# A change to a kernel

A Trainium2 kernel in Tile for eight cores. Each change is traced through the code before it is run; then its result is given, and at the end why.

## The inputs

From the reference program:

~~~python
kernel_name = 'mk_macaron_d1_jaxref_r4_6d1dfb'
~~~

The reference program's inputs, by name, type and shape, before any split over the cores:

~~~text
L0_attn_x: bfloat16 [4, 1024, 256]
L0_attn_proj_w: bfloat16 [2, 256, 1024]
L0_attn_proj_b: bfloat16 [2, 1024]
L0_attn_reto_w: bfloat16 [2, 256, 256]
L0_attn_reto_b: bfloat16 [2, 256]
L0_attn_ln1_g: bfloat16 [2, 256]
L0_attn_ln1_b: bfloat16 [2, 256]
L0_attn_ln2_g: bfloat16 [2, 256]
L0_attn_ln2_b: bfloat16 [2, 256]
L0_attn_ffn1_w: bfloat16 [2, 256, 1024]
L0_attn_ffn1_b: bfloat16 [2, 1024]
L0_attn_ffn2_w: bfloat16 [2, 1024, 256]
L0_attn_ffn2_b: bfloat16 [2, 256]
L0_attn_lnf_g: bfloat16 [256]
L0_attn_lnf_b: bfloat16 [256]
L0_ffn_router_w: bfloat16 [256, 16]
L0_ffn_router_bias: bfloat16 [16]
L0_ffn_expert_gate_w: bfloat16 [15, 256, 128]
L0_ffn_expert_up_w: bfloat16 [15, 256, 128]
L0_ffn_expert_down_w: bfloat16 [15, 128, 256]
L0_ffn_conv_w: bfloat16 [128, 256, 3]
L0_ffn_shared_up_w: bfloat16 [256, 128]
L0_ffn_shared_down_w: bfloat16 [128, 256]
~~~

## The kernel

This version passes the check below.

~~~python
import numpy as np
import concourse.bass as bass
import concourse.tile as tile
from concourse import mybir
from concourse.libnrt import PhysicalAddress, get_dma_mask_from_physical, logical_to_physical_core_id
F32 = mybir.dt.float32
BF = mybir.dt.bfloat16
F16 = mybir.dt.float16
ACT = mybir.ActivationFunctionType
ALU = mybir.AluOpType
AX = mybir.AxisListType
EPS = 1e-5
NE = 15
T = 256
NB = 3
DVE_EVERY = 2
AHEAD = 200
GROUP = [list(range(8))]
def input_shard_spec():
    return {"L0_attn_x": (("core_a", "core_b"), None, None)}
def _consts():
    head = np.arange(256) // 16
    gam = 1.0 - 2.0 ** (-5.0 - head.astype(np.float64))
    n = np.arange(T)
    def chan(a):
        return a.reshape(2, 128, -1).transpose(1, 0, 2).reshape(128, -1)
    gq = chan(gam[:, None] ** (n[None, :] - 128.0))
    gk = chan(gam[:, None] ** (128.0 - n[None, :]))
    g = np.concatenate([gq, gk], 1).astype(np.float32)
    p = np.arange(128)
    blk = (p[:, None] // 16 == p[None, :] // 16).astype(np.float64)
    pm = ((p[:, None] % 32) // 16 == (np.arange(32)[None, :] // 16)).astype(np.float64)
    ev = ((p // 16) % 2 == 0).astype(np.float64)[:, None]
    f = np.concatenate([ev, 1 - ev, pm, blk], 1).astype(np.float32)
    sel = np.zeros((16, NE, 128))
    for e in range(NE):
        sel[e, e, :] = 1.0
    sel = sel.reshape(16, NE * 128).astype(np.float16)
    r = np.zeros((2, 128, 12), np.float32)
    g256 = chan((gam ** 256)[:, None])
    for par in range(2):
        r[par, :, 0:2] = g256 if par else 0.0
        r[par, :, 2:4] = g256 ** 3 if par else g256
        r[par, :, 4:6] = g256 ** 2
        r[par, :, 6:8] = g256 if par else 0.0
        r[par, :, 8] = par
        r[par, :, 9] = 1 - par
        r[par, :, 10] = par
        r[par, :, 11] = 1.0
        r[par, 0:2, 11] = par
    return g, f, sel, r.reshape(2 * 128, 12)
def kernel(tc, ins, outs):
    nc = tc.nc
    g_np, f_np, s_np, r_np = _consts()
    g_d = nc.inline_tensor(g_np, name="c_g")
    f_d = nc.inline_tensor(f_np, name="c_f")
    s_d = nc.inline_tensor(s_np, name="c_s")
    r_d = nc.inline_tensor(r_np, name="c_r")
    x_d = ins["L0_attn_x"][0]
    out = outs[0]
    with (
        tc.sbuf_pool(name="const", bufs=1) as cp,
        tc.sbuf_pool(name="wts", bufs=1) as wp,
        tc.sbuf_pool(name="act", bufs=1) as ap,
        tc.sbuf_pool(name="work", bufs=3) as wk,
        tc.sbuf_pool(name="small", bufs=3) as sm,
        tc.psum_pool(name="ps", bufs=4) as ps,
    ):
        body = tc.block(name="body", schedule_with_timeline_sim=True)
        body.__enter__()
        vpid = nc.vector.partition_id()
        partner = (vpid // 2) * 2 + (1 - vpid % 2)
        dum = cp.tile([1, 2], F32, name="dum")
        nc.vector.memset(dum[:], 0.0)
        nc.scalar.activation(dum[:], dum[:], ACT.Silu)
        xb = [ap.tile([128, 2, 256], BF, name=f"xb{s}") for s in range(2)]
        xq = ap.tile([128, 2, 2, 256], BF, name="xq", tag="gathered1_B")
        nc.sync.dma_start(xq[:], x_d[0:2 * T, :].rearrange("(q t p) d -> p q t d", p=128, t=2))
        cf = cp.tile([128, f_np.shape[1]], F32, name="cf")
        nhalf = cp.tile([128, 4], F32, name="nhalf")[:]
        nc.gpsimd.memset(nhalf, -0.5)
        def on_diagonal(dt, name, op=ALU.is_equal):
            t = cp.tile([128, 128], dt, name=name)
            nc.gpsimd.memset(t[:], 1.0)
            nc.gpsimd.affine_select(t[:], t[:], pattern=[[1, 128]], compare_op=op, fill=0.0, base=0, channel_multiplier=-1)
            return t[:]
        ident32 = on_diagonal(F32, "ident32")
        ident = on_diagonal(F16, "ident")
        par = nc.sync.partition_id() % 2
        rw = wp.tile([128, 2, 16], BF, name="rw")
        nc.scalar.dma_start(rw[:], ins["L0_ffn_router_w"][:, :].rearrange("(p j) e -> p j e", j=2))
        xh = ap.tile([4, 256], BF, name="xh")
        nc.vector.tensor_copy(xb[0][:], xq[:, bass.ds(vpid % 2, 1), :, :].rearrange("p q t d -> p (q t) d"))
        nc.scalar.dma_start(xh[0:2, :], x_d[T - 2:T, :])
        gw = wp.tile([128, NE, 2, 128], BF, name="gw")
        uw = wp.tile([128, NE, 2, 128], BF, name="uw")
        dw = wp.tile([128, NE, 256], BF, name="dw")
        def load_experts(e0, e1):
            es = slice(e0, e1)
            nc.sync.dma_start(gw[:, es], ins["L0_ffn_expert_gate_w"][es].rearrange("e (p j) i -> p e j i", j=2))
            nc.sync.dma_start(uw[:, es], ins["L0_ffn_expert_up_w"][es].rearrange("e (p j) i -> p e j i", j=2))
            nc.sync.dma_start(dw[:, es], ins["L0_ffn_expert_down_w"][es].rearrange("e i h -> i e h"))
        load_experts(0, 2)
        rb = wp.tile([128, 16], BF, name="rb")
        nc.scalar.dma_start(rb[:], ins["L0_ffn_router_bias"][:].partition_broadcast(128))
        sel = cp.tile([16, NE, 128], F16, name="sel")
        nc.scalar.dma_start(sel[:], s_d[:, :].rearrange("p (e m) -> p e m", m=128))
        load_experts(2, 4)
        nc.sync.dma_start(xb[1][:], x_d[bass.ds(par * T + 2 * T, T), :].rearrange("(t p) d -> p t d", p=128))
        nc.sync.dma_start(xh[2:4, :], x_d[bass.ds(par * T + 2 * T - 2, 2), :])
        load_experts(4, 7)
        load_experts(7, 11)
        load_experts(11, 15)
        fac = cp.tile([128, 12], F32, name="fac")
        nc.sync.dma_start(fac[:], r_d[bass.ds(par * 128, 128), :])
        cw = ap.tile([128, 768], BF, name="cw", tag="gathered0_B")
        nc.sync.dma_start(cw[:], ins["L0_ffn_conv_w"][:, :, :].rearrange("i h k -> i (h k)"))
        suw = wp.tile([128, 2, 128], BF, name="suw")
        nc.sync.dma_start(suw[:], ins["L0_ffn_shared_up_w"][:, :].rearrange("(p j) i -> p j i", j=2))
        sdw = wp.tile([128, 256], BF, name="sdw")
        nc.sync.dma_start(sdw[:], ins["L0_ffn_shared_down_w"][:, :])
        ev = cf[:, 0:1]
        od = cf[:, 1:2]
        pmask = cf[:, 2:34]
        blk = cf[:, 34:162]
        vec = cp.tile([52, 128], BF, name="vec")
        row = 0
        vrow = {}
        for nm in ("ln1_g", "ln1_b", "ln2_g", "ln2_b"):
            nc.sync.dma_start(vec[row:row + 4, :], ins["L0_attn_" + nm][:, :].rearrange("l (j p) -> (l j) p", p=128))
            vrow[nm] = row
            row += 4
        for nm in ("proj_b", "ffn1_b"):
            nc.sync.dma_start(vec[row:row + 16, :], ins["L0_attn_" + nm][:, :].rearrange("l (j p) -> (l j) p", p=128))
            vrow[nm] = row
            row += 16
        nvec = row
        gg = cp.tile([128, 2, 2, T], F32, name="gg")
        nc.sync.dma_start(gg[:], g_d[:, :].rearrange("p (a j n) -> p a j n", a=2, j=2))
        nc.sync.dma_start(cf[:], f_d[:, :])
        pw, ow, f1w, f2w = [], [], [], []
        frow = cp.tile([128, 2 * 256], BF, name="frow")
        nc.vector.memset(frow[:], 0.0)
        for l in range(2):
            t = wp.tile([128, 2, 1024], BF, name=f"pw{l}")
            nc.sync.dma_start(t[:], ins["L0_attn_proj_w"][l].rearrange("(j p) n -> p j n", p=128))
            pw.append(t)
            nc.sync.dma_start(frow[0:1, l * 256:l * 256 + 256], ins["L0_attn_proj_b"][l:l + 1, 512:768])
            t = wp.tile([128, 2, 256], BF, name=f"ow{l}")
            nc.sync.dma_start(t[:], ins["L0_attn_reto_w"][l].rearrange("(j p) n -> p j n", p=128))
            ow.append(t)
            t = wp.tile([128, 2, 1024], BF, name=f"f1w{l}")
            nc.sync.dma_start(t[:], ins["L0_attn_ffn1_w"][l].rearrange("(j p) n -> p j n", p=128))
            f1w.append(t)
            t = wp.tile([128, 8, 256], BF, name=f"f2w{l}")
            nc.sync.dma_start(t[:], ins["L0_attn_ffn2_w"][l].rearrange("(j p) n -> p j n", p=128))
            f2w.append(t)
        obias = cp.tile([128, 4, 256], BF, name="obias")
        for l in range(2):
            nc.sync.dma_start(obias[:, 2 * l], ins["L0_attn_reto_b"][l:l + 1, :].rearrange("o d -> (o d)").partition_broadcast(128))
            nc.sync.dma_start(obias[:, 2 * l + 1], ins["L0_attn_ffn2_b"][l:l + 1, :].rearrange("o d -> (o d)").partition_broadcast(128))
        lnf = cp.tile([128, 2, 256], BF, name="lnf")
        nc.sync.dma_start(lnf[:, 0], ins["L0_attn_lnf_g"][:].partition_broadcast(128))
        nc.sync.dma_start(lnf[:, 1], ins["L0_attn_lnf_b"][:].partition_broadcast(128))
        identb = on_diagonal(BF, "identb")
        caus = on_diagonal(F16, "caus", ALU.is_ge)
        ones = cp.tile([128, 128], BF, name="ones")
        nc.vector.memset(ones[:], 0.0)
        nc.vector.memset(ones[0:1, :], 1.0)
        vpads = []
        for s in range(2):
            v = ap.tile([128, 2, 8, 64], F16, name=f"vpad{s}")
            nc.vector.memset(v[:], 0.0)
            vpads.append(v)
        cwT = wp.tile([128, 3, 2, 128], BF, name="cwT")
        vecT = cp.tile([128, nvec], F32, name="vecT")
        hbx = cp.tile([128, 16], F32, name="hbx")
        def prep_conv():
            for k in range(3):
                for j in range(2):
                    pt = ps.tile([128, 8, 128], BF, name="ptc", tag="accB", bufs=1)[:, 0]
                    nc.tensor.transpose(pt, cw[:].rearrange("p (h s) -> p h s", s=6)[:, :, j * 3 + k], identb)
                    nc.scalar.copy(cwT[:, k, j], pt)
        def prep_vec():
            pv0 = ps.tile([128, 1024], BF, name="pv0", tag="accB", bufs=1)[:, 0:nvec]
            nc.tensor.transpose(pv0, vec[:nvec, :], identb[0:nvec, 0:nvec])
            nc.vector.tensor_copy(vecT[:], pv0)
            nc.vector.tensor_scalar(hbx[:], vecT[:, vrow["proj_b"]:vrow["proj_b"] + 16], 0.5, None, op0=ALU.mult)
        def behind(inst, lead):
            tc.add_manual_dep(inst.ins, lead.ins.name, mybir.DependencyInfo(mybir.DependencyClass.NoSync, mybir.DependencyReason.DATA), reason="issue order")
        table = {"now": "silu", "silu": [], "gelu": []}
        def in_turn(kind, inst):
            if kind != table["now"]:
                table["now"] = kind
                table[kind] = []
            other = table["gelu" if kind == "silu" else "silu"]
            for o in other:
                behind(inst, o)
            table[kind].append(inst)
        def col(nm, i):
            return vecT[:, vrow[nm] + i:vrow[nm] + i + 1]
        hb = {}
        tal = {}
        own = {}
        def ahead(f):
            def g(*a, **k):
                with tc.high_priority(offset=AHEAD):
                    return f(*a, **k)
            return g
        class Stream:
            def __init__(self, s):
                self.s = s
                self.n = "AB"[s]
                self.x1 = self.at([128, 2, 256], F32, "x1")
                self.y = self.at([128, 2, 256], F32, "y")
            def at(self, shape, dt, name):
                return ap.tile(shape, dt, name=f"{name}_{self.n}", tag=f"{name}_{self.n}")
            def st(self, shape, dt, name, bufs=2):
                return sm.tile(shape, dt, name=f"{name}_{self.n}", tag=f"{name}_{self.n}", bufs=bufs)
            @ahead
            def stats(self, src, twice=False):
                mv = self.st([128, 2, 2], F32, "mv")
                n = 4 if twice else 2
                rs = self.st([128, 4], F32, "rs")[:, 0:n]
                ve = self.st([128, 4], F32, "ve")[:, 0:n]
                for t in range(2):
                    st = self.st([128, 6], F32, "bst", 4)
                    nc.vector.bn_stats(st[:], src[:, t])
                    nc.vector.bn_aggr(mv[:, t], st[:])
                nc.vector.tensor_scalar(ve[:, 0:2], mv[:, :, 1], EPS, None, op0=ALU.add)
                if twice:
                    nc.vector.tensor_scalar(ve[:, 2:4], mv[:, :, 1], 1.0 + EPS, EPS * EPS, op0=ALU.mult, op1=ALU.add)
                self.last_pow = nc.gpsimd.tensor_tensor(rs, ve, nhalf[:, 0:n], op=ALU.pow)
                return mv, rs
            @ahead
            def normalise(self, dst, src, mv, rs):
                nm = self.st([128, 2], F32, "nm")
                nc.vector.scalar_tensor_tensor(nm[:], mv[:, :, 0], -1.0, rs, op0=ALU.mult, op1=ALU.mult)
                nc.vector.tensor_scalar(dst[:, 0], src[:, 0], mv[:, 0, 0:1], rs[:, 0:1], op0=ALU.subtract, op1=ALU.mult)
                nc.scalar.activation(dst[:, 1], src[:, 1], ACT.Identity, bias=nm[:, 1:2], scale=rs[:, 1:2])
            @ahead
            def to_channels(self, xn, dst, g, b):
                pt = ps.tile([128, 2, 2, T], F16, name="pt", tag="acc" + self.n, bufs=1)
                for t in range(2):
                    for j in range(2):
                        nc.tensor.transpose(pt[:, 0, j, t * 128:(t + 1) * 128], xn[:, t, j * 128:(j + 1) * 128], ident)
                nc.scalar.activation(dst[:, 0], pt[:, 0, 0], ACT.Identity, bias=b(0), scale=g(0))
                nc.vector.tensor_scalar(dst[:, 1], pt[:, 0, 1], g(1), b(1), op0=ALU.mult, op1=ALU.add)
            @ahead
            def moe_in(self, xsrc, first):
                mv, rs = self.stats(xsrc)
                self.xn = xn = self.at([128, 2, 256], F32, "xn")
                if first and self.s == 0:
                    for t in range(2):
                        nc.vector.tensor_scalar(xn[:, t], xsrc[:, t], mv[:, t, 0:1], rs[:, t:t + 1], op0=ALU.subtract, op1=ALU.mult)
                else:
                    self.normalise(xn, xsrc, mv, rs)
                self.xnT = xnT = self.at([128, 2, 2 + T], F16, "xnT")
                self.xnL = xnL = self.at([128, 2, T], BF, "xnL")
                pt = ps.tile([128, 2, T], F32, name="ptf", tag="acc" + self.n, bufs=1)
                for t in range(2):
                    for j in range(2):
                        nc.tensor.transpose(pt[:, j, t * 128:(t + 1) * 128], xn[:, t].rearrange("p (c j) -> p c j", j=2)[:, :, j], ident32)
                nc.scalar.copy(xnT[:, :, 2:2 + T], pt[:])
                nc.vector.tensor_tensor(xnL[:], pt[:], xnT[:, :, 2:2 + T], op=ALU.subtract)
            def halo_send(self):
                hin = self.st([128, 4], F16, "hin", 1)
                nc.gpsimd.tensor_copy(hin[:].rearrange("p (j k) -> p j k", j=2), self.xnT[:, :, T:T + 2])
                hall = self.at([128, 8, 4], F16, "hall")
                with tc.collective(replica_groups=GROUP, shared_outs=[hall[:]], sems=1, stream=self.n) as cc:
                    (rv,) = cc.sems
                    inc = cc.remote_dma_broadcast_einops(hall[:], hin[:], remote_sem=rv, repeat="R p f -> S p R f")
                    cc.wait_inc(rv, inc, acquire=[hall[:]])
                hb[self.s] = hall
            def halo_recv(self):
                dst = self.xnT[:, :, 0:2]
                def slot(k):
                    return hb[k][:, bass.ds(partner, 1), :].rearrange("p r (j k) -> p (r j) k", j=2)
                if self.s == 0:
                    nc.vector.tensor_scalar(dst, slot(0), fac[:, 8:9], None, op0=ALU.mult)
                else:
                    ht = self.st([128, 2, 2], F32, "ht", 1)
                    nc.vector.tensor_scalar(ht[:], slot(0), fac[:, 9:10], None, op0=ALU.mult)
                    nc.vector.scalar_tensor_tensor(dst, slot(1), fac[:, 10:11], ht[:], op0=ALU.mult, op1=ALU.add)
            @ahead
            def router(self):
                lg_ps = ps.tile([128, 16, 2, 16], F32, name="lg_ps", tag="acc" + self.n, bufs=1)[:, 0]
                for t in range(2):
                    for j in range(2):
                        ts = slice(t * 128, (t + 1) * 128)
                        for k, xs in enumerate((self.xnT[:, j, 2 + t * 128:2 + (t + 1) * 128], self.xnL[:, j, ts])):
                            mm = nc.tensor.matmul(lg_ps[:, t], xs, rw[:, j], start=(t + j + k == 0), stop=(j + k == 2), skip_group_check=True)
                            if t + j + k == 0:
                                lead = mm
                            else:
                                behind(mm, lead)
                st = self.st
                lg = st([128, 2, 16], F32, "lg", 1)
                nc.vector.tensor_tensor(lg[:], lg_ps[:], rb[:].unsqueeze(1).to_broadcast([128, 2, 16]), op=ALU.add)
                m8 = st([128, 2, 8], F32, "m8", 1)
                for t in range(2):
                    nc.vector.max(m8[:, t], lg[:, t])
                ex = st([128, 2, 16], F32, "ex", 1)
                nc.vector.tensor_tensor(ex[:], lg[:], m8[:, :, 0:1].to_broadcast([128, 2, 16]), op=ALU.subtract)
                nc.scalar.activation(ex[:], ex[:], ACT.Tanh, scale=0.5)
                dn = st([128, 2, 16], F32, "dn", 1)
                nc.vector.tensor_scalar(dn[:], ex[:], -1.0, 1.0, op0=ALU.mult, op1=ALU.add)
                nc.vector.reciprocal(dn[:], dn[:])
                self.msk = msk = st([128, 2, 16], F32, "msk", 1)
                nc.vector.tensor_tensor(msk[:], lg[:], m8[:, :, 1:2].to_broadcast([128, 2, 16]), op=ALU.is_ge)
                zz = st([128, 2], F32, "zz", 1)
                nc.vector.tensor_reduce(zz[:], dn[:], axis=AX.X, op=ALU.add)
                nc.vector.tensor_scalar(zz[:], zz[:], 8.0, 1e-6, op0=ALU.subtract, op1=ALU.mult)
                nc.vector.scalar_tensor_tensor(msk[:].rearrange("p a b -> p (a b)"), dn[:].rearrange("p a b -> p (a b)"), 0.5, msk[:].rearrange("p a b -> p (a b)"), op0=ALU.subtract, op1=ALU.mult)
                s12 = st([128, 2], F32, "s12", 1)
                nc.vector.tensor_reduce(s12[:], msk[:], axis=AX.X, op=ALU.add)
                nc.vector.tensor_tensor(s12[:], zz[:], s12[:], op=ALU.add)
                nc.vector.reciprocal(s12[:], s12[:])
                nc.vector.tensor_tensor(msk[:], msk[:], s12[:].unsqueeze(2).to_broadcast([128, 2, 16]), op=ALU.mult)
                ct_ps = ps.tile([16, 2, T], F32, name="ct_ps", tag="acc" + self.n, bufs=1)[:, 0]
                for t in range(2):
                    nc.tensor.transpose(ct_ps[:, t * 128:(t + 1) * 128], msk[:, t], ident32)
                self.cT = ct = self.at([16, T], F16, "cT")
                nc.vector.tensor_copy(ct[:], ct_ps)
                if self.pe_bc < 8:
                    dr = tc.dram_tile([16, T], F16, name=f"ctd_{self.n}_{self.first}")
                    nc.sync.dma_start(dr[:], ct[:])
                    self.bc = self.at([128, NE + 1, T], F16, "big")
                    for e0 in range(0, NE, 5):
                        self.last_bc = nc.sync.dma_start(self.bc[:, e0:e0 + 5], dr[e0:e0 + 5, :].rearrange("e n -> (e n)").partition_broadcast(128).rearrange("p (e n) -> p e n", e=5))
            def gate_up(self, q):
                xnT = self.xnT
                gp = ps.tile([128, 2, T], F32, name="gp", tag=self.tag(), bufs=NB)
                up = ps.tile([128, 2, T], F32, name="up", tag=self.tag(), bufs=NB)
                for i in range(2):
                    e = 2 * q + i
                    if e < NE:
                        for j in range(2):
                            nc.tensor.matmul(gp[:, i], gw[:, e, j], xnT[:, j, 2:2 + T], start=(j == 0), stop=(j == 1), skip_group_check=True)
                        for j in range(2):
                            nc.tensor.matmul(up[:, i], uw[:, e, j], xnT[:, j, 2:2 + T], start=(j == 0), stop=(j == 1), skip_group_check=True)
                    else:
                        for m in range(6):
                            k, j = m // 2, m % 2
                            nc.tensor.matmul(gp[:, i], cwT[:, k, j], xnT[:, j, k:k + T], start=(m == 0), stop=(m == 5), skip_group_check=True)
                        for j in range(2):
                            nc.tensor.matmul(up[:, i], suw[:, j], xnT[:, j, 2:2 + T], start=(j == 0), stop=(j == 1), skip_group_check=True)
                sg = wk.tile([128, 2, T], self.sdt, name="sg", tag="sg" + self.n, bufs=2)
                in_turn("silu", nc.scalar.activation(sg[:], gp[:], ACT.Silu))
                h1 = wk.tile([128, 2, T], self.mdt, name="h1", tag="h1" + self.n, bufs=4 if self.s == 0 else 7)
                if self.s == 0 and not self.first:
                    uc = wk.tile([128, 2, T], F16, name="uc", tag="uc", bufs=2)
                    nc.scalar.copy(uc[:], up[:])
                    up = uc
                nc.vector.tensor_tensor(h1[:], up[:], sg[:], op=ALU.mult)
                return h1
            def down(self, q, h1, late=False):
                h2 = wk.tile([128, 2, T], F16, name="h2", tag="h2" + self.n)
                full = 2 * q + 1 < NE
                if q < self.pe_bc:
                    bc = ps.tile([128, 2, T], F32, name="bc", tag=self.tag(), bufs=NB)
                    for i in range(2 if full else 1):
                        nc.tensor.matmul(bc[:, i], sel[:, 2 * q + i], self.cT[:], start=True, stop=True, skip_group_check=True)
                else:
                    bc = self.bc[:, 2 * q:2 * q + 2]
                if full:
                    eng = nc.gpsimd if q in self.pool_q else nc.vector
                    eng.tensor_tensor(h2[:], bc[:, :], h1[:], op=ALU.mult)
                else:
                    nc.vector.tensor_tensor(h2[:, 0], bc[:, 0], h1[:, 0], op=ALU.mult)
                    nc.vector.tensor_copy(h2[:, 1], h1[:, 1])
                if late:
                    return h2
                for t in range(2):
                    self.add_up(q, h2, t)
            def add_up(self, q, h2, t):
                for i in range(2):
                    e = 2 * q + i
                    mm = nc.tensor.matmul(self.acc[:, t], h2[:, i, t * 128:(t + 1) * 128], dw[:, e] if e < NE else sdw[:], start=(e == 0 and t == 0), stop=(e == NE), skip_group_check=True)
                    if e == 0 and t == 0:
                        self.lead = mm
                    else:
                        behind(mm, self.lead)
            def residual(self, res):
                hc = self.st([128, 2], F32, "hc", 1)
                nc.gpsimd.tensor_scalar(hc[:], self.msk[:, :, 15], 0.5, None, op0=ALU.mult)
                self.r = r = self.at([128, 2, 256], F32, "r")
                for t in range(2):
                    nc.scalar.activation(r[:, t], self.xn[:, t], ACT.Identity, scale=hc[:, t:t + 1])
                    nc.gpsimd.tensor_tensor(r[:, t], r[:, t], res[:, t], op=ALU.add)
            def moe_out(self, dst):
                for t in range(2):
                    nc.vector.scalar_tensor_tensor(dst[:, t], self.acc[:, t], 0.5, self.r[:, t], op0=ALU.mult, op1=ALU.add)
            def tag(self):
                self.turn += 1
                alone = self.both and (self.first or not alive[0])
                return "mm" + ("AB"[self.turn % 2] if alone else self.n)
            def moe(self, xsrc, dst, first, pe_bc, mid=None):
                self.pe_bc = pe_bc
                self.first = first
                self.mdt = F16
                self.sdt = F32 if first else F16
                self.turn = 0
                self.pool_q = (1, 3, 5) if first and self.s == 1 else ()
                self.both = (self.s == 0) == first
                if not (first and self.s == 1):
                    self.moe_in(xsrc, first)
                if not first:
                    self.halo_send()
                yield
                h1s = {}
                self.router()
                self.acc = ps.tile([128, 2, 256], F32, name="acc", tag="acc" + self.n, bufs=1)
                for q in range(3):
                    h1s[q] = self.gate_up(q)
                    yield
                for q in range(3, 8):
                    if q == 5:
                        self.residual(xsrc)
                    if q == 3 and mid:
                        mid()
                    if q == 7 and not first:
                        self.halo_recv()
                    h1s[q] = self.gate_up(q)
                    self.down(q - 3, h1s[q - 3])
                    yield
                if dst is None:
                    h2s = {}
                    for q in range(5, 8):
                        h2s[q] = self.down(q, h1s[q], late=True)
                    for t in range(2):
                        for q in range(5, 8):
                            self.add_up(q, h2s[q], t)
                        nc.vector.scalar_tensor_tensor(self.ob[t][:], self.acc[:, t], 0.5, self.r[:, t], op0=ALU.mult, op1=ALU.add)
                    return
                for q in range(5, 8):
                    self.down(q, h1s[q])
                    yield
                self.moe_out(dst)
            def biased(self, i, at):
                yb = self.at([128, 2, 256], F32, "yb")
                for t in range(2):
                    behind(nc.gpsimd.tensor_tensor(yb[:, t], self.y[:, t], obias[:, i], op=ALU.add), at)
                return yb
            def attn(self, l):
                s, at, st, y = self.s, self.at, self.st, self.y
                lnx = at([128, 2, 256], F16, "lnx")
                lnT = at([128, 2, T], F16, "lnT")
                if l == 0:
                    mv, rs = self.stats(self.x1, twice=True)
                    self.normalise(lnx, self.x1, mv, rs[:, 2:4])
                    for t in range(2):
                        nc.vector.tensor_scalar(y[:, t], self.x1[:, t], mv[:, t, 0:1], rs[:, t:t + 1], op0=ALU.subtract, op1=ALU.mult)
                else:
                    mv, rs = self.stats(y)
                    self.normalise(lnx, y, mv, rs)
                rb_at = self.last_pow
                self.to_channels(lnx, lnT, lambda j: col("ln1_g", 2 * l + j), lambda j: col("ln1_b", 2 * l + j))
                yield
                kT = at([128, 2, T], F16, "kT")
                qT = at([128, 2, T], F16, "qT")
                qeo = at([128, 2, 2, T], F16, "qeo")
                ktok = at([128, 2, 256], F16, "ktok")
                gate = at([128, 2, T], F16, "gate")
                vpad = vpads[s]
                def projT(m0):
                    pp = ps.tile([128, 2, T], F32, name="pp", tag="mm" + self.n, bufs=NB)
                    for i in range(2):
                        for j in range(2):
                            nc.tensor.matmul(pp[:, i], pw[l][:, j, (m0 + i) * 128:(m0 + i + 1) * 128], lnT[:, j], start=(j == 0), stop=(j == 1), skip_group_check=True)
                    return pp
                pp = projT(2)
                for j in range(2):
                    nc.vector.scalar_tensor_tensor(kT[:, j], pp[:, j], col("proj_b", 8 * l + 2 + j), gg[:, 1, j], op0=ALU.add, op1=ALU.mult)
                pvv = ps.tile([128, 2, 256], F32, name="pvv", tag="mm" + self.n, bufs=NB)
                for t in range(2):
                    for j in range(2):
                        nc.tensor.matmul(pvv[:, t], lnT[:, j, t * 128:(t + 1) * 128], pw[l][:, j, 512:768], start=(j == 0), stop=False, skip_group_check=True)
                    nc.tensor.matmul(pvv[:, t], ones[:], frow[:, l * 256:l * 256 + 256], start=False, stop=True, skip_group_check=True)
                for t in range(2):
                    vsrc = pvv[:, t].rearrange("p (a i d) -> p a i d", a=8, i=2)
                    for i in range(2):
                        nc.scalar.copy(vpad[:, t, :, i * 48:i * 48 + 16], vsrc[:, :, i])
                pt = ps.tile([128, 2, 2, 256], F16, name="ptk", tag="acc" + self.n, bufs=1)[:, 0]
                for t in range(2):
                    for j in range(2):
                        nc.tensor.transpose(pt[:, t, j * 128:(j + 1) * 128], kT[:, j, t * 128:(t + 1) * 128], ident)
                nc.vector.tensor_copy(ktok[:], pt)
                us = ps.tile([128, 4, 2, 2, 32], F32, name="us", tag="acc" + self.n, bufs=1)[:, 0]
                lead = [None] * 4
                for t in range(2):
                    for u in range(t, 2):
                        for j in range(2):
                            for g in range(4):
                                cs = slice(j * 128 + g * 32, j * 128 + g * 32 + 32)
                                vv = vpad[:, t, j * 4 + g].rearrange("p (i d) -> p i d", i=4)[:, 0::3, :]
                                mm = nc.tensor.matmul(us[g * 32:(g + 1) * 32, u, j], ktok[:, t, cs], vv, start=lead[g] is None, stop=True, skip_group_check=True)
                                if lead[g] is None:
                                    lead[g] = mm
                                else:
                                    behind(mm, lead[g])
                rst = at([128, 2, 2, 32], F32, f"rst{l}")
                nc.vector.tensor_tensor(rst[:].rearrange("p t j c -> p (t j) c"), us.rearrange("p t j c -> p (t j) c"), pmask.unsqueeze(1).to_broadcast([128, 4, 32]), op=ALU.mult)
                own[l, s] = rst
                tall = at([128, 8, 64], F32, f"tall{l}")
                with tc.collective(replica_groups=GROUP, shared_outs=[tall[:]], sems=1, stream=self.n) as cc:
                    (rv,) = cc.sems
                    inc = cc.remote_dma_broadcast_einops(tall[:], rst[:, 1].rearrange("p a b -> p (a b)"), remote_sem=rv, repeat="R p f -> S p R f")
                    cc.wait_inc(rv, inc, acquire=[tall[:]])
                tal[l, s] = tall
                yield
                pp = projT(0)
                for j in range(2):
                    nc.vector.scalar_tensor_tensor(qT[:, j], pp[:, j], col("proj_b", 8 * l + j), gg[:, 0, j], op0=ALU.add, op1=ALU.mult)
                nc.vector.tensor_scalar(qeo[:, :, 0], qT[:], ev, None, op0=ALU.mult)
                nc.vector.tensor_scalar(qeo[:, :, 1], qT[:], od, None, op0=ALU.mult)
                def expand(src, name):
                    dst = at([128, 2, 128], F16, name)
                    for j in range(2):
                        nc.vector.tensor_tensor(dst[:, j].rearrange("p (a c) -> p a c", a=4), src[:, j:j + 1].to_broadcast([128, 4, 32]), blk.rearrange("p (a c) -> p a c", a=4), op=ALU.mult)
                    return dst
                ublk = expand(rst[:, 0], "ublk")
                yield
                ret = ps.tile([128, 2, T], F32, name="ret", tag="acc" + self.n, bufs=1)
                first = nc.tensor.matmul(ret[:, 0, 128:256], ublk[:, 0], qT[:, 0, 128:256], start=True, stop=False, skip_group_check=True)
                behind(nc.tensor.matmul(ret[:, 1, 128:256], ublk[:, 1], qT[:, 1, 128:256], start=False, stop=False, skip_group_check=True), first)
                for c in range(2):
                    yield
                    cs = slice(c * 128, (c + 1) * 128)
                    ssb = []
                    for g in range(4):
                        sp = ps.tile([128, 2, 2, 128], F32, name="sp", tag="mm" + self.n, bufs=NB)
                        gs = slice(g * 32, (g + 1) * 32)
                        for j in range(2):
                            last_sp = nc.tensor.matmul(sp[:, j], kT[gs, j, cs], qeo[gs, j, :, cs], start=(j == 0), stop=True, skip_group_check=True)
                        sb = wk.tile([128, 4, 128], F16, name="sb", tag="sb" + self.n, bufs=5)
                        if g % DVE_EVERY == 0:
                            nc.vector.tensor_tensor(sb[:], sp[:].rearrange("p a b n -> p (a b) n"), caus.unsqueeze(1).to_broadcast([128, 4, 128]), op=ALU.mult)
                        else:
                            nc.scalar.copy(sb[:], sp[:].rearrange("p a b n -> p (a b) n"))
                            nc.gpsimd.affine_select(sb[:], sb[:], pattern=[[0, 4], [1, 128]], compare_op=ALU.is_ge, fill=0.0, base=0, channel_multiplier=-1)
                        ssb.append(sb)
                    for g in range(4):
                        for j in range(2):
                            for v in range(2):
                                mm = nc.tensor.matmul(ret[g * 32:(g + 1) * 32, j, cs], vpad[:, c, j * 4 + g, v * 32:(v + 1) * 32], ssb[g][:, j * 2 + v], start=False, stop=False, skip_group_check=True)
                                behind(mm, first)
                                behind(mm, last_sp)
                yield
                pp = projT(6)
                xo = wk.tile([128, 2, T], F32, name="xo", tag="xo" + self.n, bufs=1)
                th = wk.tile([128, 2, T], F32, name="th", tag="th" + self.n, bufs=1)
                for j in range(2):
                    hb_j = hbx[:, 8 * l + 6 + j:8 * l + 7 + j]
                    nc.scalar.activation(th[:, j], pp[:, j], ACT.Tanh, bias=hb_j, scale=0.5)
                    nc.scalar.activation(xo[:, j], pp[:, j], ACT.Identity, bias=hb_j, scale=0.5)
                nc.vector.scalar_tensor_tensor(gate[:], th[:], 1.0, xo[:], op0=ALU.add, op1=ALU.mult)
                yield
                sin = st([128, 2, 32], F32, "sin", 1)
                def slot(k):
                    return tal[l, k][:, bass.ds(partner, 1), :].rearrange("p r f -> p (r f)")
                for j in range(2):
                    js = slice(j * 32, (j + 1) * 32)
                    if s == 0:
                        nc.vector.tensor_scalar(sin[:, j], slot(0)[:, js], fac[:, j:j + 1], None, op0=ALU.mult)
                    else:
                        nc.vector.tensor_scalar(sin[:, j], own[l, 0][:, 1, j], fac[:, 4 + j:5 + j], None, op0=ALU.mult)
                        nc.vector.scalar_tensor_tensor(sin[:, j], slot(0)[:, js], fac[:, 2 + j:3 + j], sin[:, j], op0=ALU.mult, op1=ALU.add)
                        nc.vector.scalar_tensor_tensor(sin[:, j], slot(1)[:, js], fac[:, 6 + j:7 + j], sin[:, j], op0=ALU.mult, op1=ALU.add)
                tblk = expand(sin, "tblk")
                for j in range(2):
                    behind(nc.tensor.matmul(ret[:, j], tblk[:, j], qT[:, j], start=False, stop=True, skip_group_check=True), first)
                yield
                retg = at([128, 2, T], F16, "retg")
                nc.vector.tensor_tensor(retg[:], ret[:], gate[:], op=ALU.mult)
                yb = self.biased(2 * l, rb_at)
                po = ps.tile([128, 2, 256], F32, name="po", tag="mm" + self.n, bufs=NB)
                for t in range(2):
                    for j in range(2):
                        nc.tensor.matmul(po[:, t], retg[:, j, t * 128:(t + 1) * 128], ow[l][:, j], start=(j == 0), stop=(j == 1), skip_group_check=True)
                for t in range(2):
                    nc.vector.tensor_tensor(y[:, t], yb[:, t], po[:, t], op=ALU.add)
                yield
                mv, rs = self.stats(y)
                lnx2 = at([128, 2, 256], F16, "lnx")
                self.normalise(lnx2, y, mv, rs)
                lnT2 = at([128, 2, T], F16, "lnT")
                self.to_channels(lnx2, lnT2, lambda j: col("ln2_g", 2 * l + j), lambda j: col("ln2_b", 2 * l + j))
                yield
                hT = at([128, 8, T], F16, "big")
                for m in range(0, 8, 2):
                    pp = ps.tile([128, 2, T], F32, name="pf", tag="mm" + self.n, bufs=NB)
                    for i in range(2):
                        for j in range(2):
                            nc.tensor.matmul(pp[:, i], f1w[l][:, j, (m + i) * 128:(m + i + 1) * 128], lnT2[:, j], start=(j == 0), stop=(j == 1), skip_group_check=True)
                    for i in range(2):
                        in_turn("gelu", nc.scalar.activation(hT[:, m + i], pp[:, i], ACT.Gelu, bias=col("ffn1_b", 8 * l + m + i)))
                yield
                yb = self.biased(2 * l + 1, self.last_pow)
                po = ps.tile([128, 2, 256], F32, name="po2", tag="acc" + self.n, bufs=1)
                for m in range(8):
                    for t in range(2):
                        mm = nc.tensor.matmul(po[:, t], hT[:, m, t * 128:(t + 1) * 128], f2w[l][:, m], start=(m == 0 and t == 0), stop=(m == 7), skip_group_check=True)
                        if m == 0 and t == 0:
                            lead = mm
                        else:
                            behind(mm, lead)
                with tc.high_priority(offset=AHEAD):
                    for t in range(2):
                        nc.vector.tensor_tensor(y[:, t], yb[:, t], po[:, t], op=ALU.add)
            @ahead
            def final_ln(self):
                x1, y = self.x1, self.y
                for t in range(2):
                    nc.gpsimd.tensor_tensor(x1[:, t], x1[:, t], lnf[:, 1], op=ALU.add)
                mv, rs = self.stats(y)
                z = self.at([128, 2, 256], F32, "xn")
                for t in range(2):
                    nc.vector.scalar_tensor_tensor(z[:, t], y[:, t], mv[:, t, 0:1], lnf[:, 0], op0=ALU.subtract, op1=ALU.mult)
                for t in range(2):
                    nc.vector.scalar_tensor_tensor(x1[:, t], z[:, t], rs[:, t:t + 1], x1[:, t], op0=ALU.mult, op1=ALU.add)
            def send_out(self):
                s = self.s
                every = self.at([128, 8, 512], BF, "big")
                with tc.collective(replica_groups=GROUP, shared_outs=[every[:]], sems=1, stream=self.n) as cc:
                    (rv,) = cc.sems
                    inc = cc.remote_dma_broadcast_einops(every[:], self.ob[:].rearrange("p t d -> p (t d)"), remote_sem=rv, repeat="R p f -> S p R f")
                    cc.wait_inc(rv, inc, acquire=[every[:]])
                for b in range(4):
                    eng = nc.sync if b % 2 == 0 else nc.scalar
                    st_ = eng.dma_start(
                        out[b, s * 512:(s + 1) * 512, :].rearrange("(h p) d -> p h d", p=128),
                        every[:, 2 * b:2 * b + 2].rearrange("p r (t d) -> p (r t) d", t=2),
                    )
                    if s == 0 and eng is nc.sync:
                        behind(st_, B.last_bc)
        A, B = Stream(0), Stream(1)
        alive = [True, True]
        def halos():
            st = sm.tile([4, 6], F32, name="hst", bufs=1)
            mv = sm.tile([4, 2], F32, name="hmv", bufs=1)
            nc.vector.bn_stats(st[:], xh[:])
            nc.vector.bn_aggr(mv[:], st[:])
            rs = sm.tile([4, 2], F32, name="hrs", bufs=1)
            nc.gpsimd.tensor_scalar(rs[:, 0:1], mv[:, 1:2], EPS, None, op0=ALU.add)
            nc.gpsimd.tensor_tensor(rs[:, 1:2], rs[:, 0:1], nhalf[0:4, 0:1], op=ALU.pow)
            nc.gpsimd.tensor_tensor(rs[:, 1:2], rs[:, 1:2], fac[0:4, 11:12], op=ALU.mult)
            xhn = sm.tile([4, 256], F16, name="xhn", bufs=1)
            nc.vector.tensor_scalar(xhn[:], xh[:], mv[:, 0:1], rs[:, 1:2], op0=ALU.subtract, op1=ALU.mult)
            pt = ps.tile([128, 128, 2, 4], F16, name="pth", tag="accB", bufs=1)[:, 0]
            for j in range(2):
                nc.tensor.transpose(pt[:, j], xhn[:].rearrange("p (c j) -> p c j", j=2)[:, :, j], ident[0:4, 0:4])
            nc.vector.tensor_copy(A.xnT[:, :, 0:2], pt[:, :, 0:2])
            nc.vector.tensor_copy(B.xnT[:, :, 0:2], pt[:, :, 2:4])
        def mid():
            B.moe_in(xb[1], True)
            halos()
            prep_conv()
            prep_vec()
        A.ob = A.at([128, 2, 256], BF, "ob")
        B.ob = [B.at([128, 256], BF, f"ob{t}") for t in range(2)]
        gathered = [B.at([128, 8, 256], BF, f"gathered{t}") for t in range(2)]
        def run(S):
            s = S.s
            yield from S.moe(xb[s], S.x1, True, 8 if s == 0 else 0, mid if s == 0 else None)
            for l in range(2):
                yield from S.attn(l)
            if s == 0:
                for t in range(2):
                    behind(nc.gpsimd.memset(gathered[t][:], 0.0), A.last_pow)
            S.final_ln()
            yield from S.moe(S.x1, S.ob[:] if s == 0 else None, False, 0 if s == 0 else 2)
            if s == 0:
                S.send_out()
        gens = [run(A), run(B)]
        steps = [0, 0]
        def step(i):
            if alive[i]:
                alive[i] = next(gens[i], "end") != "end"
                steps[i] += 1
        def until(i, n):
            while alive[i] and steps[i] < n:
                step(i)
        until(0, 7)
        while steps[0] < 35:
            step(0)
            step(1)
        until(1, 34)
        until(0, 35)
        while any(alive):
            step(0)
            step(1)
        body.__exit__(None, None, None)
        with tc.collective(replica_groups=GROUP, shared_outs=[g[:] for g in gathered], sems=2, stream="B") as cc:
            for arm in tc.SwitchCoreId([mybir.EngineType.Pool], n=512):
                rank = arm.logical % 8
                phys = [logical_to_physical_core_id(arm.logical - rank + r, arm.node_id_4) for r in range(8)]
                masks = [get_dma_mask_from_physical(p, phys[0]) for p in phys]
                to = PhysicalAddress.from_phys(phys[0], node_id=arm.node_id_4)
                if rank:
                    for t in range(2):
                        cc.remote_dma(gathered[t][:, rank], B.ob[t][:], remote_sem=cc.sems[t], pid=to.pnc, routing_id=to.rid, dma_engine_mask=masks[rank])
                else:
                    cc.wait_entry_barrier(synchronizes=[g[:] for g in gathered])
                    for t in range(2):
                        cc.wait_inc(cc.sems[t], sum(bin(m).count("1") for m in masks[1:]), acquire=[gathered[t][:]])
        def rows(b0, b1, h0, h1, t):
            o = out[b0:b1, 512:1024, :].rearrange("b (h t p) d -> p b h t d", h=2, t=2)
            return o[:, :, h0:h1, t]
        for t in range(2):
            nc.scalar.dma_start(out=rows(0, 1, 0, 1, t)[:, 0, 0], in_=B.ob[t][:])
        for t in range(2):
            g = gathered[t][:].rearrange("p (b h) d -> p b h d", h=2)
            nc.scalar.dma_start(out=rows(0, 1, 1, 2, t)[:, 0, 0], in_=g[:, 0, 1])
            for b in range(1, 4):
                nc.sync.dma_start(out=rows(b, b + 1, 0, 2, t)[:, 0], in_=g[:, b])
~~~

## The check

Each version is built for the chip and then run in the instruction-level simulator with its race detector on. The run must end, and the outputs must be finite and agree with the reference within bounds. A version can fail by a data race, a semaphore race, a deadlock, NaN or inf, wrong values, a read of memory that it has not written, or a refusal by the build. The simulator fills memory that was never written with NaN and refuses most reads of bytes that still belong to an earlier tile. Tile gives a tile its slot at its first write; tiles of one tag take their slots in the order in which the code first writes them, while other ready work may be reordered; a deadlock over slots is found when the kernel is built.

## Change 1, to the kernel above

~~~diff
--- before.py
+++ after.py
@@ -411,10 +411,11 @@
                 h1s = {}
                 self.router()
                 self.acc = ps.tile([128, 2, 256], F32, name="acc", tag="acc" + self.n, bufs=1)
-                for q in range(3):
+                late = 5 if dst is None else 3
+                for q in range(late):
                     h1s[q] = self.gate_up(q)
                     yield
-                for q in range(3, 8):
+                for q in range(late, 8):
                     if q == 5:
                         self.residual(xsrc)
                     if q == 3 and mid:
@@ -422,18 +423,18 @@
                     if q == 7 and not first:
                         self.halo_recv()
                     h1s[q] = self.gate_up(q)
-                    self.down(q - 3, h1s[q - 3])
+                    self.down(q - late, h1s[q - late])
                     yield
                 if dst is None:
                     h2s = {}
-                    for q in range(5, 8):
+                    for q in range(8 - late, 8):
                         h2s[q] = self.down(q, h1s[q], late=True)
                     for t in range(2):
-                        for q in range(5, 8):
+                        for q in range(8 - late, 8):
                             self.add_up(q, h2s[q], t)
                         nc.vector.scalar_tensor_tensor(self.ob[t][:], self.acc[:, t], 0.5, self.r[:, t], op0=ALU.mult, op1=ALU.add)
                     return
-                for q in range(5, 8):
+                for q in range(8 - late, 8):
                     self.down(q, h1s[q])
                     yield
                 self.moe_out(dst)
~~~

### Trace

1. The diff, hunk by hunk.
 - `late = 5 if dst is None else 3` is a new local integer. It replaces the constant 3 in the range of the opening `gate_up` loop and in the start of the mixed loop. It touches how many `h1` tiles are made before the first `down`, and so tags `h1B`, `sgB`, `mmB`.
 - `self.down(q - late, h1s[q - late])` sets which expert pairs are handled in the mixed loop: tag `h2B`, tile `self.acc`, indices of `h1s`.
 - `range(8 - late, 8)` for the `down(..., late=True)` calls and for the `add_up` calls in the `dst is None` branch: tag `h2B` and the bank of `acc`.
 - `range(8 - late, 8)` in the final loop of the other branch.

2. Which calls take 5? `run` calls `S.moe(xb[s], S.x1, True, ...)` for both streams, so `dst` is a tile and `late` is 3. The second call passes `S.ob[:] if s == 0 else None`, so only stream B's second `moe` has `dst is None`. For the other three calls the ranges are 0..2, 3..7 and 5..7, exactly as before. The last loop, reached only when `dst` is not None, is always `range(5, 8)`. Those parts close as unchanged.

3. Trips for stream B's second `moe`. Opening loop: `gate_up` for q = 0, 1, 2, 3, 4. Mixed loop: q=5 makes h1[5] and runs `down(0)`; q=6 runs `down(1)`; q=7 runs `down(2)`. Tail: `down(3..7, late=True)`. Pairs 0 to 7 each get one `down`, and the keys of `h2s` are 3..7, which `add_up` reads over the same range. Yields: 1 + 5 + 3 = 9, before 1 + 3 + 5 = 9. The interleaving counts are the same.

4. Do the guards in the mixed loop still fire? `q == 5` calls `self.residual(xsrc)`, and 5 is the first trip. `q == 3 and mid` no longer occurs, but `mid` is passed only to A's first call (`mid if s == 0 else None` there, default None here). `q == 7 and not first` still runs `halo_recv` ahead of `gate_up(7)`, whose convolution reads `xnT[:, j, k:k + T]`. `self.r` is written at q=5, before its read in the tail. Closed.

5. Is there room for the `h1` tiles? The line is `bufs=4 if self.s == 0 else 7`. For B, 7 slots: h1[0..6] take all seven, with h1[6] written in the q=6 trip. h1[7] needs the slot of h1[0], whose readers are in `down(0)`, traced at q=5 and waiting on nothing later than it. `down(0)` has q < `pe_bc` = 2, so its `bc` comes from PSUM; its `h2` goes straight to `add_up`. h1[0] frees without needing h1[7]. Closed by the count 7.

6. PSUM `mm` tags have NB=3. The first-write order at the end is gp5, up5, bc0, gp6, up6, bc1, gp7, up7. Each is released by its `Silu`, its `h1` product, or its `h2` product, none of which needs a later tile of the tag, given step 5. Closed.

7. Slots of `h2B`. The line is `h2 = wk.tile([128, 2, T], F16, name="h2", tag="h2" + self.n)` with no `bufs`, and the pool is `tc.sbuf_pool(name="work", bufs=3)`. So `h2B` has three slots. For pairs 0, 1, 2 in the mixed loop, `down` runs both `add_up` calls at once, so each slot is freed by its four matmuls. The tail then writes h2[3], h2[4], h2[5] into the three slots.

8. Question: where does h2[6] get its slot? First writes go in code order, so h2[6] comes after h2[3], h2[4] and h2[5], which hold all three slots; it needs one of them, and the first that can free is that of h2[3], once all readers of h2[3] are finished. Those readers are `add_up(3, h2s[3], 0)` and `add_up(3, h2s[3], 1)`: each multiplies `h2[:, i, t * 128:(t + 1) * 128]` for its own `t`. Both are needed, including t=1. Similarly h2[7] needs both readers of h2[4].

9. Where does `add_up(3, ..., 1)` stand? The tail is
 `for t in range(2):` / `for q in range(8 - late, 8): self.add_up(q, h2s[q], t)` / `nc.vector.scalar_tensor_tensor(self.ob[t][:], self.acc[:, t], ...)`.
 The sequence is: matmuls of pairs 3, 4, 5, 6, 7 into `acc[:, 0]`; the Vector read of `acc[:, 0]`; matmuls of pairs 3..7 into `acc[:, 1]`; the Vector read of `acc[:, 1]`. The matmuls of pairs 6 and 7 for t=0 need h2[6] and h2[7].

10. Question: can the matmuls of pair 3 for t=1 be moved ahead, as other ready work may be reordered? Their only printed manual edge is `behind(mm, self.lead)`, and the lead is long past. But `acc` is `[128, 2, 256]` fp32: 2 × 256 × 4 = 2048 bytes per partition, exactly one 2 KiB bank on all four quadrants. `acc[:, 0]` and `acc[:, 1]` share that bank. The Trainium skill's PSUM page states that a TensorE write and a VectorE read in the same bank and quadrant collide even at disjoint columns. Tile's dependency tracking accordingly serialises any pair of accesses by two engines to one bank of a tensor. So the t=1 matmul of pair 3, traced after the Vector read of `acc[:, 0]`, waits for that read. Moving it earlier is ruled out by that edge, whatever the order among TensorE instructions themselves.

11. The chain closes on itself. The write of h2[6] waits for the release of h2[3]. That release waits for `add_up(3, ., 1)`. That waits for the Vector read of `acc[:, 0]`. That read waits for `add_up(6, ., 0)` by data through `acc[:, 0]`. That reads h2[6]. No edge depends on timing.

12. Cross-check with the earlier count: with three late pairs, 5, 6 and 7, the tail holds exactly three `h2` tiles and each first write needs only slots of pairs 2, 3, 4, whose `add_up` calls were already traced for both t. Three slots suffice for three, and not for five. The 7 slots of `h1B` would cover the change, but `h2B` was not raised with it.

13. Remaining places. `self.bc[:, 2 * q:2 * q + 2]` for q ≥ 2 reads the same rows of the `big` tile, only later. `B.last_bc` is set in `router`, unchanged. Collectives and their semaphores are not touched, and the operands' shapes, dtypes and engines are as before. For q=7, `full` is false (2·7+1 = 15, not < 15) and the odd branch is unchanged. No second fault is found.

14. Forecast: the cycle in step 11 is certain on every schedule, because three slots cannot hold five tiles that all live past the first Vector read of the shared bank. It is a deadlock over slots, met when the kernel is built, before any value, race or memory check can be reached.

Verdict before the run: it deadlocks (chance of passing: 3 in 100).

### Result

The version deadlocked.

~~~text
concourse.bass_interp.DeadlockException: Deadlock detected!
Tile h2_2445 (needed by I-2446, InstTensorTensor from kernel.py::368) is waiting for a slot of tag 'h2B' of pool 'work' (bufs=3); all of that tag's slots are held by h2_2439, h2_2441, h2_2443.
If the tiles on a line above must be live at the same time, raise bufs= for their tag or give some of them another tag.
Core 0, ins I-2448, InstTensorTensor from kernel.py::370 deadlocked waiting for instruction I-2446, InstTensorTensor from kernel.py::368 to start in instruction I-2448
Core 0, ins I-2449, InstTensorCopy from kernel.py::371 deadlocked waiting for instruction I-2446, InstTensorTensor from kernel.py::368 to start in instruction I-2449
Core 0, ins I-2456, InstMatmult from kernel.py::379 deadlocked waiting for instruction I-2446, InstTensorTensor from kernel.py::368 to complete in instruction I-2456
Core 0, ins I-2457, InstMatmult from kernel.py::379 deadlocked waiting for instruction I-2446, InstTensorTensor from kernel.py::368 to complete in instruction I-2457
Core 0, ins I-2457, InstMatmult from kernel.py::379 deadlocked waiting for instruction I-2456, InstMatmult from kernel.py::379 to start in instruction I-2457
Core 0, ins I-2458, InstMatmult from kernel.py::379 deadlocked waiting for instruction I-2448, InstTensorTensor from kernel.py::370 to complete in instruction I-2458
Core 0, ins I-2458, InstMatmult from kernel.py::379 deadlocked waiting for instruction I-2457, InstMatmult from kernel.py::379 to start in instruction I-2458
Core 0, ins I-2459, InstMatmult from kernel.py::379 deadlocked waiting for instruction I-2449, InstTensorCopy from kernel.py::371 to complete in instruction I-2459
Core 0, ins I-2460, InstTensorScalarPtr from kernel.py::435 deadlocked waiting f
~~~

## Trying a fix

Steps 7 to 11 found it: `h2_2445` is h2[6], and `h2_2439`, `h2_2441`, `h2_2443` are h2[3], h2[4], h2[5], holding all of `h2B` (bufs=3). The tail needs five live slots. Tag `sbB` has five, equally large and idle after attention; the message is cut.

~~~diff
--- before.py
+++ after.py
@@ -356,5 +356,5 @@
                 return h1
             def down(self, q, h1, late=False):
-                h2 = wk.tile([128, 2, T], F16, name="h2", tag="h2" + self.n)
+                h2 = wk.tile([128, 2, T], F16, name="h2", tag=("sb" if late else "h2") + self.n, bufs=5 if late else 3)
                 full = 2 * q + 1 < NE
                 if q < self.pe_bc:
~~~

Pairs 3 to 7 then take five slots of `sbB`, whose earlier `sb` tiles were last read in B's attention; no late tile waits for another. An `sb` and an `h2` tile both take 1024 bytes per partition, so SBUF does not grow. Pairs 0 to 2 keep `h2B`, and `h1B` has its seven slots. Values and accumulation order stay. The remaining risk is a second cycle behind the cut message, such as over PSUM slots, which seems small. Chance of passing: 90 in 100.

The patched version passed the check.

The run confirms that five slots break the cycle and that no second fault stood behind it; the patched version was not run on a chip. The patch cures the fault. It adds no order between the late tiles, and `late = 5` stays whole. What it gives up is separation from attention's tiles: tiles 3 to 7 now follow the `sb` tiles of B's attention. A's tail calls `down` without `late=True`, so no other place needs mending.

## Why change 1 failed

A tag has to have a slot for each tile that is live at once, and a tile lives until all its readers and writers have run. This rests on the rule that Tile gives slots at first writes in the order of the code.

Before the change the tail deferred only `range(5, 8)`: three tiles for the pool's default `bufs=3`, so each waited only for the `add_up` calls of pairs 2, 3 and 4, and none for a t=1 matmul of the tail.

On a chip. The build stops while the instructions are being ordered, so no program exists and nothing reaches a chip.

The trace in hindsight. The forecast was right, and by the true cause. Steps 7 to 11 decided it and hold: three `h2B` slots, five late tiles, and the t=1 matmuls held behind the Vector read of the shared `acc` bank.

The first result settles which tag blocks: the message names `h2B`, as step 8 said, and the waiting tile is the fourth of the tail. Step 10 rested on Tile's bank-level tracking, not on a printed line of `kernel`; the printed part of the message fits it, but breaks off at the Vector read of line 435, before any t=1 matmul.

The printed part of the message names none of the tags of steps 5 and 6. The patched version leaves those tags as the change had them and passes, which bears out both steps.

To carry over. When a change raises the number of results kept for a deferred second pass, count every tag those results use, not only the one that already has spare slots. Compare the count with `bufs` or the pool's default, and check whether any slot can free before the last of them is written.
